# Start-up of the expert scatter (zero rows of the sums, first waits), chunk loop of the tensor engine in stage 2, and the stage 1 position of the rstd step

A Trainium2 kernel in raw Bass, reviewed for correctness before it was run.

## The reference

~~~python
import numpy as np
import jax
import jax.numpy as jnp
def _softmax(x, axis=-1):
    return jax.nn.softmax(x, axis=axis)
def _gelu(x):
    return jax.nn.gelu(x, approximate=True)
def _silu(x):
    return jax.nn.silu(x)
def _sigmoid(x):
    return jax.nn.sigmoid(x)
def _layernorm(x, axis=-1, eps=1e-05):
    m = jnp.mean(x, axis=axis, keepdims=True)
    v = jnp.var(x, axis=axis, keepdims=True)
    return (x - m) / jnp.sqrt(v + eps)
def _scatter_add(tgt, idx, src, axis=0):
    return tgt.at[idx].add(src)
def _segment_sum(src, seg, n):
    return jax.ops.segment_sum(src, seg, n)
kernel_name = 'mk_prb_d1_jaxref_r4_4b6281'
def setup_inputs(seed: int=0):
    np.random.seed(seed)
    _w = jnp.asarray
    def _L0_attn_setup():
        import jax, jax.numpy as jnp
        import numpy as np
        D_MODEL, D_STATE, D_CONV, EXPAND = (512, 16, 4, 2)
        D_INNER = EXPAND * D_MODEL
        DT_RANK = -(-D_MODEL // 16)
        B_SZ, L = (2, 256)
        def _mamba_forward(hidden_states, in_proj_w, conv_w, conv_b, x_proj_w, dt_proj_w, dt_proj_b, A, D, out_proj_w):
            proj = jnp.einsum('bld,ed->ble', hidden_states, in_proj_w)
            x, gate = jnp.split(proj, 2, axis=-1)
            xc = x.transpose(0, 2, 1)
            xc = jax.lax.conv_general_dilated(xc, conv_w[:, None, :], window_strides=(1,), padding=[(D_CONV - 1, 0)], feature_group_count=D_INNER, dimension_numbers=('NCH', 'OIH', 'NCH'))
            xc = jax.nn.silu(xc + conv_b[None, :, None])
            xt = xc.transpose(0, 2, 1)
            ssm = jnp.einsum('bld,ed->ble', xt, x_proj_w)
            ts, Bm, Cm = jnp.split(ssm, [DT_RANK, DT_RANK + D_STATE], axis=-1)
            dt = jnp.einsum('blr,dr->bld', ts, dt_proj_w)
            dt = jax.nn.softplus(dt + dt_proj_b)
            def step(state, inp):
                dt_t, x_t, B_t, C_t = inp
                dA = jnp.exp(dt_t[..., None] * A)
                dBx = dt_t[..., None] * B_t[:, None, :] * x_t[..., None]
                state = state * dA + dBx
                y = jnp.einsum('bds,bs->bd', state, C_t)
                return (state, y)
            xs = (dt.transpose(1, 0, 2), xt.transpose(1, 0, 2), Bm.transpose(1, 0, 2), Cm.transpose(1, 0, 2))
            state0 = jnp.zeros((hidden_states.shape[0], D_INNER, D_STATE), jnp.float32)
            _, ys = jax.lax.scan(step, state0, xs)
            y = ys.transpose(1, 0, 2) + xt * D
            y = y * jax.nn.silu(gate)
            return jnp.einsum('bld,ed->ble', y, out_proj_w)
        key = jax.random.key(seed)
        ks = jax.random.split(key, 10)
        s = 0.02
        return {'hidden_states': jax.random.normal(ks[0], (B_SZ, L, D_MODEL), jnp.float32), 'in_proj_w': jax.random.normal(ks[1], (2 * D_INNER, D_MODEL), jnp.float32) * s, 'conv_w': jax.random.normal(ks[2], (D_INNER, D_CONV), jnp.float32) * 0.1, 'conv_b': jax.random.normal(ks[3], (D_INNER,), jnp.float32) * 0.1, 'x_proj_w': jax.random.normal(ks[4], (DT_RANK + 2 * D_STATE, D_INNER), jnp.float32) * s, 'dt_proj_w': jax.random.normal(ks[5], (D_INNER, DT_RANK), jnp.float32) * s, 'dt_proj_b': jax.random.normal(ks[6], (D_INNER,), jnp.float32) * 0.1 - 4.0, 'A': -jax.random.uniform(ks[7], (D_INNER, D_STATE), jnp.float32, 1.0, 16.0), 'D': jnp.ones((D_INNER,), jnp.float32), 'out_proj_w': jax.random.normal(ks[8], (D_MODEL, D_INNER), jnp.float32) * s}
    _L0_attn_in = _L0_attn_setup()
    def _L0_ffn_setup():
        import jax, jax.numpy as jnp
        import numpy as np
        E, K, H, I = (64, 6, 512, 352)
        NS = 2
        IS = NS * I
        CAP = 64
        T_TOKENS = (1, 256)
        SCALE = 0.02
        def _moe_infer(x, gate_w, w_gate, w_up, w_down):
            T = x.shape[0]
            TK = T * K
            logits = x @ gate_w.T
            scores = jax.nn.softmax(logits, axis=-1)
            topk_w, topk_i = jax.lax.top_k(scores, K)
            flat_i = topk_i.reshape(-1)
            flat_w = topk_w.reshape(-1)
            token_ids = jnp.arange(TK, dtype=jnp.int32) // K
            order = jnp.argsort(flat_i)
            sorted_e = flat_i[order]
            counts = jnp.bincount(flat_i, length=E)
            starts = jnp.concatenate([jnp.zeros((1,), counts.dtype), jnp.cumsum(counts)[:-1]])
            pos_sorted = jnp.arange(TK) - starts[sorted_e]
            pos = jnp.zeros((TK,), jnp.int32).at[order].set(pos_sorted.astype(jnp.int32))
            valid = pos < CAP
            slot = jnp.where(valid, pos, CAP)
            buf = jnp.zeros((E, CAP + 1, H), x.dtype).at[flat_i, slot].set(x[token_ids])
            g = jnp.einsum('ech,ehi->eci', buf, w_gate)
            u = jnp.einsum('ech,ehi->eci', buf, w_up)
            y = jnp.einsum('eci,eih->ech', jax.nn.silu(g) * u, w_down)
            out_slots = y[flat_i, slot] * (flat_w * valid)[:, None]
            return out_slots.reshape(T, K, H).sum(axis=1)
        key = jax.random.key(seed)
        ks = jax.random.split(key, 8)
        f32 = jnp.float32
        return {'hidden_states': jax.random.normal(ks[0], (*T_TOKENS, H), f32), 'gate_w': jax.random.normal(ks[1], (E, H), f32) * SCALE, 'w_gate': jax.random.normal(ks[2], (E, H, I), f32) * SCALE, 'w_up': jax.random.normal(ks[3], (E, H, I), f32) * SCALE, 'w_down': jax.random.normal(ks[4], (E, I, H), f32) * SCALE, 'sw_gate': jax.random.normal(ks[5], (H, IS), f32) * SCALE, 'sw_up': jax.random.normal(ks[6], (H, IS), f32) * SCALE, 'sw_down': jax.random.normal(ks[7], (IS, H), f32) * SCALE}
    _L0_ffn_in = _L0_ffn_setup()
    _d = {'L0_attn_hidden_states': _L0_attn_in['hidden_states'], 'L0_attn_in_proj_w': _L0_attn_in['in_proj_w'], 'L0_attn_conv_w': _L0_attn_in['conv_w'], 'L0_attn_conv_b': _L0_attn_in['conv_b'], 'L0_attn_x_proj_w': _L0_attn_in['x_proj_w'], 'L0_attn_dt_proj_w': _L0_attn_in['dt_proj_w'], 'L0_attn_dt_proj_b': _L0_attn_in['dt_proj_b'], 'L0_attn_A': _L0_attn_in['A'], 'L0_attn_D': _L0_attn_in['D'], 'L0_attn_out_proj_w': _L0_attn_in['out_proj_w'], 'L0_ffn_gate_w': _L0_ffn_in['gate_w'], 'L0_ffn_w_gate': _L0_ffn_in['w_gate'], 'L0_ffn_w_up': _L0_ffn_in['w_up'], 'L0_ffn_w_down': _L0_ffn_in['w_down'], 'L0_ffn_sw_gate': _L0_ffn_in['sw_gate'], 'L0_ffn_sw_up': _L0_ffn_in['sw_up'], 'L0_ffn_sw_down': _L0_ffn_in['sw_down']}
    _x0 = _d['L0_attn_hidden_states']
    _d['L0_attn_hidden_states'] = jax.random.normal(jax.random.fold_in(jax.random.key(seed), 1), (1, 2048, 512), dtype=_x0.dtype)
    del _x0
    return _d
def reference(L0_attn_hidden_states, L0_attn_in_proj_w, L0_attn_conv_w, L0_attn_conv_b, L0_attn_x_proj_w, L0_attn_dt_proj_w, L0_attn_dt_proj_b, L0_attn_A, L0_attn_D, L0_attn_out_proj_w, L0_ffn_gate_w, L0_ffn_w_gate, L0_ffn_w_up, L0_ffn_w_down, L0_ffn_sw_gate, L0_ffn_sw_up, L0_ffn_sw_down):
    def _L0_attn_ref(hidden_states, in_proj_w, conv_w, conv_b, x_proj_w, dt_proj_w, dt_proj_b, A, D, out_proj_w):
        import jax, jax.numpy as jnp
        import numpy as np
        D_MODEL, D_STATE, D_CONV, EXPAND = (512, 16, 4, 2)
        D_INNER = EXPAND * D_MODEL
        DT_RANK = -(-D_MODEL // 16)
        B_SZ, L = (2, 256)
        def _mamba_forward(hidden_states, in_proj_w, conv_w, conv_b, x_proj_w, dt_proj_w, dt_proj_b, A, D, out_proj_w):
            proj = jnp.einsum('bld,ed->ble', hidden_states, in_proj_w)
            x, gate = jnp.split(proj, 2, axis=-1)
            xc = x.transpose(0, 2, 1)
            xc = jax.lax.conv_general_dilated(xc, conv_w[:, None, :], window_strides=(1,), padding=[(D_CONV - 1, 0)], feature_group_count=D_INNER, dimension_numbers=('NCH', 'OIH', 'NCH'))
            xc = jax.nn.silu(xc + conv_b[None, :, None])
            xt = xc.transpose(0, 2, 1)
            ssm = jnp.einsum('bld,ed->ble', xt, x_proj_w)
            ts, Bm, Cm = jnp.split(ssm, [DT_RANK, DT_RANK + D_STATE], axis=-1)
            dt = jnp.einsum('blr,dr->bld', ts, dt_proj_w)
            dt = jax.nn.softplus(dt + dt_proj_b)
            def step(state, inp):
                dt_t, x_t, B_t, C_t = inp
                dA = jnp.exp(dt_t[..., None] * A)
                dBx = dt_t[..., None] * B_t[:, None, :] * x_t[..., None]
                state = state * dA + dBx
                y = jnp.einsum('bds,bs->bd', state, C_t)
                return (state, y)
            xs = (dt.transpose(1, 0, 2), xt.transpose(1, 0, 2), Bm.transpose(1, 0, 2), Cm.transpose(1, 0, 2))
            state0 = jnp.zeros((hidden_states.shape[0], D_INNER, D_STATE), jnp.float32)
            _, ys = jax.lax.scan(step, state0, xs)
            y = ys.transpose(1, 0, 2) + xt * D
            y = y * jax.nn.silu(gate)
            return jnp.einsum('bld,ed->ble', y, out_proj_w)
        return _mamba_forward(hidden_states, in_proj_w, conv_w, conv_b, x_proj_w, dt_proj_w, dt_proj_b, A, D, out_proj_w)
    def _L0_ffn_ref(hidden_states, gate_w, w_gate, w_up, w_down, sw_gate, sw_up, sw_down):
        import jax, jax.numpy as jnp
        import numpy as np
        E, K, H, I = (64, 6, 512, 352)
        NS = 2
        IS = NS * I
        CAP = 64
        T_TOKENS = (1, 256)
        SCALE = 0.02
        def _moe_infer(x, gate_w, w_gate, w_up, w_down):
            T = x.shape[0]
            TK = T * K
            logits = x @ gate_w.T
            scores = jax.nn.softmax(logits, axis=-1)
            topk_w, topk_i = jax.lax.top_k(scores, K)
            flat_i = topk_i.reshape(-1)
            flat_w = topk_w.reshape(-1)
            token_ids = jnp.arange(TK, dtype=jnp.int32) // K
            order = jnp.argsort(flat_i)
            sorted_e = flat_i[order]
            counts = jnp.bincount(flat_i, length=E)
            starts = jnp.concatenate([jnp.zeros((1,), counts.dtype), jnp.cumsum(counts)[:-1]])
            pos_sorted = jnp.arange(TK) - starts[sorted_e]
            pos = jnp.zeros((TK,), jnp.int32).at[order].set(pos_sorted.astype(jnp.int32))
            valid = pos < CAP
            slot = jnp.where(valid, pos, CAP)
            buf = jnp.zeros((E, CAP + 1, H), x.dtype).at[flat_i, slot].set(x[token_ids])
            g = jnp.einsum('ech,ehi->eci', buf, w_gate)
            u = jnp.einsum('ech,ehi->eci', buf, w_up)
            y = jnp.einsum('eci,eih->ech', jax.nn.silu(g) * u, w_down)
            out_slots = y[flat_i, slot] * (flat_w * valid)[:, None]
            return out_slots.reshape(T, K, H).sum(axis=1)
        orig_shape = hidden_states.shape
        x = hidden_states.reshape(-1, orig_shape[-1])
        y = _moe_infer(x, gate_w, w_gate, w_up, w_down).reshape(orig_shape)
        shared = jax.nn.silu(hidden_states @ sw_gate) * (hidden_states @ sw_up) @ sw_down
        return y + shared
    x = L0_attn_hidden_states
    xn = _layernorm(x, axis=-1)
    x = x + _L0_attn_ref(xn, L0_attn_in_proj_w, L0_attn_conv_w, L0_attn_conv_b, L0_attn_x_proj_w, L0_attn_dt_proj_w, L0_attn_dt_proj_b, L0_attn_A, L0_attn_D, L0_attn_out_proj_w) + _L0_ffn_ref(xn, L0_ffn_gate_w, L0_ffn_w_gate, L0_ffn_w_up, L0_ffn_w_down, L0_ffn_sw_gate, L0_ffn_sw_up, L0_ffn_sw_down)
    return x
_drawn_inputs = setup_inputs
def setup_inputs(seed=0):
    import zlib
    import numpy as np
    out = dict(_drawn_inputs(seed))
    spreads = {'L0_attn_D': (1.0, 0.2)}
    factors = {}
    for name, (base, spread) in spreads.items():
        noise = np.random.default_rng([zlib.crc32(name.encode()), seed]).standard_normal(out[name].shape)
        drawn = base * np.exp(spread * noise) if base else spread * noise
        out[name] = jnp.asarray(drawn.astype(out[name].dtype))
    for name, factor in factors.items():
        out[name] = (out[name] * factor).astype(out[name].dtype)
    return out
~~~

## The kernel before

This version passed the check below.

Parts that the change does not touch are left out, as marked.

~~~python
from contextlib import ExitStack
import concourse.bass as bass
from concourse import mybir
F32 = mybir.dt.float32
I32 = mybir.dt.int32
U32 = mybir.dt.uint32
F32R = mybir.dt.float32r
ALU = mybir.AluOpType
ACT = mybir.ActivationFunctionType
AX = mybir.AxisListType.X
P = 128
T, H = 2048, 512
KH = H // P
CH = 512
NCH = T // CH
TJ = CH // P
DI, NS, RANK, TAPS = 1024, 16, 32, 4
ND = DI // P
STEPS = NCH * ND
E, TOPK, CAP, I = 64, 6, 64, 352
NP = E // 2
ISH = 704
NI = (ISH + P - 1) // P
ITAIL = ISH - (NI - 1) * P
IK = [(0, 128), (128, 128), (256, 96)]
XS = H + E
ROWS = T + CAP
GS = 2
NG = NS // GS
EPS = 1e-5
HD = P // 2
NB = 4
DB = P // NB
NM = NS // NB
JD = 4
BTC = JD * NS
GATHER_AT, SCATTER_AT = 0, 4
DT_AT, GATE_AT, HH_AT = 1, 3, 5
WEIGHT_AT, SOFTPLUS_AT, SILU_AT, DT_COPY_AT, DIAG_AT = 2, 3, 4, 5, 6
X_LO_AT, X_HI_AT = 4, 5
NBUF = 4
assert NP == STEPS
def stage1(nc, io, keep):
    with ExitStack() as ctx:
        def sb(name, shape, dt=F32):
            return ctx.enter_context(nc.sbuf_tensor(name, shape, dt))
        def ps(name, shape):
            return ctx.enter_context(nc.psum_tensor(name, shape, F32))
        def sem(name):
            return ctx.enter_context(nc.semaphore(name))
# ... lines 51 to 76 left out
        with ExitStack() as own:
            eioi = own.enter_context(nc.sbuf_tensor("expert_iota_i", [P, TJ, E], I32))
# ... lines 79 to 82 left out
        sioi = sb("slot_iota_i", [E, CAP], I32)
        sio = sb("slot_iota", [E, CAP])
        eq = tile_in.wu[:, :, :, :].rearrange("p a k i -> p (a k i)")[:, 0:TOPK * TJ * E].rearrange("p (k n) -> p k n", k=TOPK)
        wu_flat = tile_in.wu[:, :, :, :].rearrange("p a k i -> p (a k i)")
        zl0, r0 = (wu_flat[:, TOPK * TJ * E + n * CH:TOPK * TJ * E + (n + 1) * CH] for n in range(2))
        val = sb("rank_if_chosen", [P, TJ, E])
        V = sb("rank_candidates", [E, CAP + CH])
        lst = sb("slot_rank", [E, CAP])
        lt1 = sb("slot_tmp1", [E, CAP])
        lt2 = sb("slot_tmp2", [E, CAP])
        lidx = sb("slot_token", [E, CAP])
        lid2 = sb("slot_token_pairs", [NP, 2 * CAP])
        lid2s = sb("slot_token_sums", [NP, 2 * CAP])
        xr = sb("conv_in", [P, ND, CH + TAPS - 1])
        xt = sb("conv_out", [P, ND, CH])
# ... lines 98 to 109 left out
        s_var, s_rstd, s_xn = sem("var_ready"), sem("rstd_ready"), sem("xn_ready")
        s_xT, s_xnT = sem("xT_in_psum"), sem("xnT_ready")
        s_lps, s_lT, s_lg = sem("logitsT_in_psum"), sem("logitsT_ready"), sem("logits_in_psum")
        s_sh, s_ex, s_sc = sem("shift_ready"), sem("exp_ready"), sem("scores_ready")
        s_val, s_vps, s_V, s_list = sem("rank_ready"), sem("rankT_in_psum"), sem("rankT_ready"), sem("chunk_searched")
        s_in, s_acc, s_conv, s_xt = sem("in_proj_in_psum"), sem("conv_first_tap"), sem("conv_done"), sem("conv_out_ready")
        s_sps, s_ssm = sem("ssm_in_psum"), sem("ssm_ready")
        s_xns, s_xts, s_bcs = sem("xn_stored"), sem("xt_stored"), sem("bc_stored")
        s_whi, s_wlo, s_xhi, s_xlo = (sem(f"{n}_in_ready") for n in ("w_hi", "w_lo", "x_hi", "x_lo"))
        s_win = [sem(f"w_in_loaded{n}") for n in range(3)]
        s_zps, s_sz, s_szs = sem("gate_in_psum"), sem("silu_gate_ready"), [sem(f"silu_gate_stored{b}") for b in range(2)]
        s_z, s_zd = sem("zeros_set"), sem("zeros_stored")
        s_dve, s_halo = sem("vector_chain"), sem("halo_moved")
        s_dt0ps, s_z0, s_dt0, s_spread = sem("first_dt_in_psum"), sem("first_softplus_parts"), sem("first_dt_ready"), sem("first_dt_spread")
        s_lid, s_lps2, s_idx = sem("lists_ready"), sem("lists_in_psum"), sem("lists_stored")
        s_xTs, s_btps, s_bt = sem("xnT_stored"), sem("BT_in_psum"), sem("BT_ready")
        order = [("x", 0), ("x", 1)]
        for d in range(2, ND):
            order += [("x", d)] + ([("gate", d - 2)] if d - 2 < ND // 2 else [])
        order += [("gate", d) for d in range(ND // 2, ND)]
        w_cut = (0, ND // 2, ND + ND // 2, 2 * ND)
        RSTD_AT, RANKS_TURN, X_TURN, SEARCHES, PER_CHUNK = 11, 12, 12, CAP // 16, (T // P) // (NCH - 1)
        bank = {tile: n % 2 for n, tile in enumerate(order)}
        XT_CUT = 5
        xt_v = io["xt_d"][0:STEPS].rearrange("(c d) p t -> c p d t", d=ND)
        xn_v = io["xn_d"][0:T, :].rearrange("(c j p) h -> c p j h", p=P, j=TJ)
        block = ctx.enter_context(nc.Block())
        @block.sync
        def _(sp):
            def load_x(c):
                if c > 0:
                    sp.wait_ge(s_x, 16 * c)
                sp.dma_start(x[:, TJ * c:TJ * c + TJ, :], io["x"][c * CH:(c + 1) * CH, :].rearrange("(j p) h -> p j h", p=P)).then_inc(s_x, 16)
            load_x(0)
            sp.dma_start(wgate[:, :, :], io["w_router"]).then_inc(s_w, 16)
            sp.dma_start(wxp[:, :, :], io["w_x_proj"]).then_inc(s_w, 16)
            sp.dma_start(cw[:, :, :], io["conv_w"]).then_inc(s_w, 16)
            sp.dma_start(cb[:, :], io["conv_b"]).then_inc(s_w, 16)
            for n in range(3):
                sp.dma_start(win[:, w_cut[n]:w_cut[n + 1], :], io["w_in"][:, w_cut[n]:w_cut[n + 1], :]).then_inc(s_win[n], 16)
            for c in range(1, NCH):
                load_x(c)
            sp.wait_ge(s_z, 1)
            sp.dma_start(io["xn_d"][T:ROWS, :], zero[0:CAP, :]).then_inc(s_zd, 16)
            def clear_sums(n):
                rows = slice(n * P, (n + 1) * P)
                for a in range(2):
                    sp.dma_start(io["moe"][a * ROWS:(a + 1) * ROWS, :][rows, :], zero[:, 0:H]).then_inc(s_zd, 16)
            def store_gates(c, tiles):
                for d in tiles:
                    sp.wait_ge(s_sz, ND * c + d + 1)
                    sp.dma_start(io["sz_d"][ND * c + d], sz[:, d % 2, :]).then_inc(s_szs[d % 2], 16)
            for c in range(NCH):
                sp.wait_ge(s_xnT, c + 1)
                sp.dma_start(io["xnT_d"][c], xnT[:, :, :]).then_inc(s_xTs, 16)
                store_gates(c, range(1))
                sp.wait_ge(s_sc, c + 1)
                sp.dma_start(xn_v[c], xs[:, :, :]).then_inc(s_xns, 16)
                store_gates(c, range(1, ND // 2))
# ... lines 169 to 178 left out
                for h in range(2):
                    for d in (ND // 2 + 2 * h, ND // 2 + 2 * h + 1):
                        store_gates(c, range(d, d + 1))
                        if c == NCH - 1:
                            sp.wait_ge(s_wlo, 2 * ND * c + X_TURN)
                            for a in range(2 * (d - ND // 2), 2 * (d - ND // 2) + 2):
                                keep["load_C"](sp, 0, a)
# ... lines 186 to 219 left out
        def _(pool):
# ... lines 221 to 227 left out
            pool.iota(tioi[:, :], [[-P, NCH * TJ]], base=T, channel_multiplier=-1).then_inc(s_const, 1)
            pool.iota(sioi[:, :], [[1, CAP]], base=0, channel_multiplier=0).then_inc(s_const, 1)
            pool.memset(BT[:, NCH * BTC:], 0.0).then_inc(keep["s_sel"], 1)
            pool.wait_ge(s_const, 1)
# ... lines 232 to 243 left out
            def first_diagonals(k):
                pool.wait_ge(s_bt, 1)
                pool.wait_ge(s_xn, 2 * TJ)
                pool.tensor_tensor(diag[:, k, :].rearrange("p (a r) -> p a r", a=ND), sel[:, :].unsqueeze(1).to_broadcast([P, ND, HD]),
                                   BT[:, k * ND:k * ND + ND].unsqueeze(2).to_broadcast([P, ND, HD]), ALU.mult).then_inc(keep["s_diag"], 1)
            def first_dt():
                pool.wait_ge(s_z0, 4)
# ... lines 251 to 272 left out
        def _(dve):
# ... lines 274 to 315 left out
            def scores(c):
# ... lines 317 to 320 left out
                settled()
                dve.tensor_tensor(xs[:, :, H:XS], ex[:, :, :], rs[:, :].unsqueeze(2).to_broadcast([P, TJ, E]), ALU.mult).then_inc(s_sc, 1)
                dve.wait_ge(s_sc, c + 1)
                for j in range(TJ):
                    chain(dve.max(m8[:, j, :], xs[:, j, H:XS]))
# ... lines 326 to 341 left out
            def search(c, part):
# ... lines 343 to 350 left out
                if part == SEARCHES - 1 and c < NCH - 1:
                    settled()
                    dve.tensor_copy(V[:, 0:CAP], lst[:, :]).then_inc(s_list, 1)
            settled()
            ln_stats(0)
# ... lines 356 to 393 left out
            settled()
            dve.tensor_copy(lid2[:, 0:CAP], lidx[0:NP, :]).then_inc(s_lid, 1)
            dve.tensor_copy(lid2[:, CAP:2 * CAP], lidx[NP:E, :]).then_inc(s_lid, 1)
            dve.tensor_copy(lid2s[:, 0:CAP], lidx[0:NP, :]).then_inc(s_lid, 1)
            dve.tensor_scalar(lid2s[:, CAP:2 * CAP], lidx[NP:E, :], float(ROWS), None, ALU.add).then_inc(s_lid, 1)
            dve.wait_ge(s_lps2, 1)
            dve.tensor_copy(gidx[:, 0:NP], pL_gather).then_inc(s_idx, 1)
# ... lines 401 to 405 left out
        def _(act):
# ... lines 407 to 416 left out
            def take_xT(c):
                act.wait_ge(s_xT, c + 1)
                if c > 0:
                    act.wait_ge(s_xTs, 16 * c)
# ... lines 421 to 437 left out
            def take_V(c):
                act.wait_ge(s_vps, c + 1)
                if c > 0:
                    act.wait_ge(s_list, c)
                act.activation(V[:, CAP:], pV, ACT.Copy).then_inc(s_V, 1)
            def take_BT(c):
                act.wait_ge(s_btps, c + 1)
# ... lines 445 to 509 left out
        def _(pe):
            pe.wait_ge(s_ident, 2)
            def turn_x(c):
# ... lines 513 to 516 left out
                for j in range(TJ):
                    pe.wait_ge(s_xn, TJ * c + (j + 1))
                    for k in range(KH):
                        ins = pe.transpose(pT[:, k, j * P:(j + 1) * P], xs[:, j, k * P:(k + 1) * P], ident[:, :])
                ins.then_inc(s_xT, 1)
            def token_halves(c, w, src, kinds, s_each, s_done):
                for k in range(kinds):
# ... lines 524 to 596 left out
def stages2and3(nc, io, keep):
    with ExitStack() as ctx:
        def sb(name, shape, dt=F32):
            return ctx.enter_context(nc.sbuf_tensor(name, shape, dt))
        def ps(name, shape):
            return ctx.enter_context(nc.psum_tensor(name, shape, F32))
        def sem(name):
            return ctx.enter_context(nc.semaphore(name))
# ... lines 605 to 607 left out
        wdt, ts, xa = tile_in.wdt, tile_in.ts, tile_in.xa
        s_par, s_xa, s_wdt, s_diag, s_C = keep["s_par"], tile_in.s_xa, tile_in.s_wdt, keep["s_diag"], keep["s_C"]
        wg, wu, s_wg, s_wu = tile_in.wg, tile_in.wu, tile_in.s_wg, tile_in.s_wu
        gb, yo, si = (keep[n] for n in ("gated", "expert_y", "scatter_rows"))
        s_gst, s_sc = keep["s_gst"], keep["s_sc"]
        wd = sb("w_down_pair", [P, 2, len(IK), H])
        rows2 = sb("step_rows", [P, 2 * TJ, CH])
# ... lines 615 to 617 left out
        with ExitStack() as own:
            dtr1 = own.enter_context(nc.sbuf_tensor("dt_blocks_odd", [P, NB, CH], F32))
            dA = own.enter_context(nc.sbuf_tensor("dA", [P, NBUF, GS, CH], F32))
        wparts1 = sb("shared_w_parts_odd", [P, 2 * 2, KH, P], F32R)
        dtr, wparts, dtx = [keep["dtr0"], dtr1], [keep["wparts0"], wparts1], keep["dtx"][:, :]
        kparts = sb("out_operand_parts", [P, 2 * 4, CH], F32R)
        hb = sb("state", [P, NBUF, GS, CH])
        hc = [sb("h_times_C", [P, NB, GS, CH])[:, :, :, :], Cb[:, ND:, :].rearrange("p (b s) t -> p b s t", s=GS)]
        carry = sb("state_carry", [P, ND + STEPS, NS])
        xg = sb("tokens_of_pair", [P, XS])
        sg = sb("sigmoid_g", [P, I])
        hh = sb("expert_h", [P, I])
        wsc = sb("score_of_slot", [P, STEPS + 2])
        gi = sb("gather_rows", [P, 2], I32)
        pB = ps("p_dBx", [P, 2, GS * CH])
        pY = ps("p_y", [P, CH])
        pG, pU = ps("p_g", [P, CH]), ps("p_u", [P, CH])
        pM = ps("p_dt", [P, CH])
        s_wd = sem("w_down_loaded")
        s_xg = sem("tokens_gathered")
        s_yz = sem("zero_rows_set")
        s_gi, s_si = sem("gather_rows_set"), sem("scatter_rows_set")
        s_dtps, s_za, s_zr, s_ze, s_zl, s_dt, s_dtc = (
            sem("dt_in_psum"), sem("dt_abs_ready"), sem("dt_relu_ready"), sem("dt_exp_ready"), sem("dt_ln_ready"),
            sem("dt_ready"), sem("dt_copied"))
        s_dtr = [sem(f"dt_block{b}_loaded") for b in range(NB)]
        s_dtx, s_dxTps, s_dxT = sem("dtx_ready"), sem("dtxT_in_psum"), [sem(f"dtxT_ready{h}") for h in range(2)]
        s_bps, s_dA, s_scan, s_hc, s_sum, s_cry = (sem("dBx_in_psum"), sem("dA_ready"), sem("scan_done"), sem("hc_ready"),
                                                   sem("hc_summed"), sem("carry_saved"))
        s_se, s_hg = sem("sigmoid_parts"), sem("silu_g_ready")
        s_xTps, s_xT, s_gps, s_ups, s_sg, s_hh, s_hTps, s_hT, s_yps, s_yo = (
            sem("tokensT_in_psum"), sem("tokensT_ready"),
            sem("expert_g_in_psum"), sem("expert_u_in_psum"), sem("sigmoid_g_ready"), sem("h_ready"), sem("hT_in_psum"), sem("hT_ready"),
            sem("expert_y_in_psum"), sem("expert_y_ready"))
        s_past = sem("wait_passed2")
        s_sz, s_xD, s_g, s_c0 = sem("silu_gate_loaded"), sem("x_times_D_ready"), sem("gated_ready"), sem("buffers_cleared")
        CLEARED = 7
        shared = [w[:, :, :, :].rearrange("p a k i -> p (a k i)").rearrange("p (k i) -> p k i", i=ISH) for w in (wg, wu)]
        xT = xc = keep["C"]
        xp = [keep["x_parts"][:, KH * n:KH * n + KH, :] for n in range(2)]
# ... lines 658 to 663 left out
        pGs, pUs = ([pB[:, b, n * CH:(n + 1) * CH] for b in range(2)] for n in range(2))
        pO = [pY, pG, pU, pM]
        rows = [min(P, ISH - m * P) for m in range(NI)]
        NK = ND + NI
# ... lines 668 to 680 left out
        x_v = io["x"].rearrange(tok, p=P, j=TJ)
        ma_v, mb_v = (io["moe"][a * ROWS:a * ROWS + T, :].rearrange(tok, p=P, j=TJ) for a in range(2))
        out_v = io["out"].rearrange("(c j p) h -> c j p h", p=P, j=TJ)
        g_v = io["g_d"][1:STEPS + 1].rearrange("(c d) p t -> c p d t", d=ND)
        block = ctx.enter_context(nc.Block())
        @block.sync
        def _(sp):
# ... lines 688 to 700 left out
            for i in range(STEPS):
# ... lines 702 to 705 left out
                else:
                    sp.sem_inc(s_wdt, 32)
                sp.wait_ge(s_gps, i + 2)
                if i + 1 < STEPS:
                    tile_in.load_gate(sp, i + 1)
                else:
                    sp.dma_start(wg[:, :, :, :].rearrange("p a k i -> p (a k i)"), io["sw_gate"]).then_inc(s_w3[0], 16)
                sp.wait_ge(s_hc, NG * ND * c + 5)
                if c + 1 < NCH:
# ... lines 715 to 722 left out
                sp.dma_start(io["g_d"][i], gb[:, 1 - i % 2, :]).then_inc(s_gst, 16)
                sp.wait_ge(s_ups, i + 2)
                if i + 1 < STEPS:
                    tile_in.load_up(sp, i + 1)
                else:
                    sp.dma_start(wu[:, :, :, :].rearrange("p a k i -> p (a k i)"), io["sw_up"]).then_inc(s_w3[1], 16)
                sp.wait_ge(s_sum, 2 * i + 3)
                if i + 2 < STEPS:
# ... lines 731 to 748 left out
            for b in range(NB):
                sp.wait_ge(s_dtr[b], 16 * NB * STEPS)
            sp.wait_ge(s_sc, 16 * (STEPS + 4))
            for b in range(2):
                sp.sem_inc(s_st[b], 16)
# ... lines 754 to 774 left out
        def _(pool):
# ... lines 776 to 778 left out
                pool.wait_ge(s_gi, n + 1)
                pool.sem_inc(s_past, 1)
                pool.indirect_dma_start(xg[:, :], None, io["xn_d"],
                                        bass.IndirectOffsetOnAxis(ap=gi[:, u:u + 1].bitcast(U32), axis=0)).then_inc(s_xg, 16)
            def scatter_rows(n, u):
                pool.wait_ge(s_sc, 16 * n + 16)
                pool.tensor_copy(si[:, u:u + 1], sidx[:, n - 1:n] if isinstance(n, int) else sidx[:, bass.ds(n - 1, 1)]).then_inc(s_si, 1)
            def scatter(n, u):
                pool.wait_ge(s_yo, n + 1)
                pool.wait_ge(s_sc, 16 * n + 32)
                pool.wait_ge(s_si, n + 1)
                pool.sem_inc(s_past, 1)
                pool.indirect_dma_start(io["moe"], bass.IndirectOffsetOnAxis(ap=si[:, u:u + 1].bitcast(U32), axis=0),
                                        yo[:, u, :], None, compute_op=ALU.add).then_inc(s_sc, 16)
            gather_rows(0, 0)
            gather(0, 0)
            for t in (hh[:, :], wsc[:, :], sz):
                pool.memset(t, 0.0).then_inc(s_c0, 1)
            pool.memset(yo[:, :, :], 0.0).then_inc(s_yz, 1)
            pool.iota(si[:, :], [[0, 2]], base=T, channel_multiplier=1).then_inc(s_si, 1)
            pool.wait_ge(s_yz, 1)
            for a in range(2):
                pool.dma_start(io["moe"][a * ROWS + T:(a + 1) * ROWS, :], yo[0:CAP, 0, :]).then_inc(s_sc, 16)
            with pool.Fori(0, NCH // 2) as cc:
                for cp in range(2):
                    c = 2 * cc + cp
                    with pool.Fori(0, ND // 2) as j:
                        for u in range(2):
                            i = ND * c + (2 * j + u)
                            pool.wait_ge(s_C, 32 * ND * c + 32 * ND)
                            for g in range(NG):
                                m, b, q = g // NB, g % NB, g % NBUF
                                if g == GATHER_AT:
                                    gather_rows(i + 1, 1 - u)
                                if g == SCATTER_AT:
                                    scatter_rows(i + 1, 1 - u)
                                pool.wait_ge(s_sum, 2 * i + (m + 1))
                                pool.wait_ge(s_scan, NG * i + (g + 5))
                                pool.tensor_tensor(hc[m][:, b, :, :], hb[:, q, :, :],
                                                   Cb[:, NM * cp + GS * m:NM * cp + GS * m + GS, :], ALU.mult).then_inc(s_hc, 1)
                                if g == GATHER_AT:
                                    pool.wait_ge(s_xT, i + 1)
                                    gather(i + 1, 1 - u)
                                if g == SCATTER_AT:
# ... lines 823 to 826 left out
            pool.sem_inc(s_base, 1)
            with pool.Fori(0, NCH) as c:
                pool.wait_ge(s_xc, 48 * c + 48)
                pool.wait_ge(s_gu, NI * c + 1)
# ... lines 831 to 838 left out
        def _(dve):
            dve.sem_inc(s_scan, 4)
            for t in (carry[:, :, :], hb[:, :, :, CH - 1], pY[:, :], pG[:, :]):
                dve.memset(t, 0.0).then_inc(s_c0, 1)
            dve.wait_ge(s_par, 48)
# ... lines 844 to 862 left out
            for c in range(NCH):
                with dve.Fori(0, ND // 2) as j:
                    for u in range(2):
                        i = ND * c + (2 * j + u)
                        for g in range(NG):
# ... lines 868 to 887 left out
                            if g == HH_AT:
                                dve.wait_ge(s_sg, i + 1)
                                dve.wait_ge(s_hTps, i + 1)
                                dve.tensor_tensor(hh[:, :], sg[:, :], pG[:, 0:I], ALU.mult).then_inc(s_hg, 1)
                            if g == HH_AT + 1:
                                dve.wait_ge(s_ups, i + 2)
                                dve.wait_ge(s_hg, i + 1)
                                dve.tensor_tensor(hh[:, :], hh[:, :], pU[:, 0:I], ALU.mult).then_inc(s_hh, 1)
            dve.sem_inc(s_res, 1)
            dve.sem_inc(s_hs, 2)
# ... lines 898 to 912 left out
            def shared_and_out(c, last):
# ... lines 914 to 924 left out
                for j in range(TJ):
# ... lines 926 to 930 left out
                    dve.tensor_tensor(res[:, j % 2, :], xc[:, bass.ds(TJ * c + j, 1), :].rearrange("p a h -> p (a h)"), pO[j][:, :], ALU.add).then_inc(s_res, 1)
            with dve.Fori(0, NCH - 1) as c:
                shared_and_out(c, False)
            with dve.Fori(NCH - 1, NCH) as c:
                shared_and_out(c, True)
        @block.scalar
        def _(act):
# ... lines 938 to 959 left out
            def take_dtxT(n, part, used):
                act.wait_ge(s_dxTps, n + 1)
                if used is not None:
                    act.wait_ge(s_bps, used)
                own = slice(part * HD, part * HD + HD)
                act.activation(dtxT.rearrange("p (j d) -> p j d", j=JD)[:, :, own],
                               pM[:, :].rearrange("p (j d) -> p j d", j=JD)[:, :, own], ACT.Copy).then_inc(s_dxT[part], 1)
            def weight_outputs(n, u):
                col = wsc[:, n:n + 1] if isinstance(n, int) else wsc[:, bass.ds(n, 1)]
                act.wait_ge(s_yps, n + 1)
                act.wait_ge(s_sc, 16 * n + 16)
                act.activation(yo[:, u, :], pG[:, :], ACT.Copy, scale=col).then_inc(s_yo, 1)
            def take_hT(n):
                act.wait_ge(s_hTps, n + 1)
                act.activation(rows2[:, 7, 0:len(IK) * P], pU[:, 0:len(IK) * P], ACT.Copy).then_inc(s_hT, 1)
            for s_first in (s_za, s_zr, s_ze, s_zl, s_dtc):
                act.sem_inc(s_first, 1)
            take_dtxT(0, 0, None)
            act.wait_ge(s_c0, CLEARED)
            act.wait_ge(s_sc, 32)
            def steps(c, cp, j):
                    for u in range(2):
                        i = ND * c + (2 * j + u)
                        d = 2 * j + u
                        for g in range(NG):
                            q, b = g % NBUF, g % NB
                            row, at = (i + (ND - 1), g + NG - NBUF) if g < NBUF else (i + ND, g - NBUF)
                            act.wait_ge(s_scan, NG * i + (g + 1))
                            act.activation(carry[:, bass.ds(row, 1), GS * at:GS * at + GS].rearrange("p a b -> p (a b)"),
                                           hb[:, q, :, CH - 1], ACT.Copy).then_inc(s_cry, 1)
                            if g < NB:
                                act.wait_ge(s_dtr[g], 16 * NB * i + 16 * NB)
                            for s in range(GS):
                                ins = act.activation(dA[:, q, s, :], dtr[u][:, b, :], ACT.Exp,
                                                     scale=A[:, bass.ds(d, 1), GS * g + s:GS * g + s + 1].rearrange("p a b -> p (a b)"))
                            ins.then_inc(s_dA, 1)
                            if g == 0:
                                act.wait_ge(s_sum, 2 * i + 1)
# ... lines 998 to 1001 left out
                            if g == WEIGHT_AT:
                                weight_outputs(i, u)
                                act.wait_ge(s_xTps, i + 1)
                                for a in range(2):
                                    r = slice(CAP * a, CAP * a + CAP)
                                    act.activation(wsc[r, bass.ds(i + 2, 1)], xg[r, bass.ds(i + (H + NP * a), 1)], ACT.Copy)
                                act.activation(rows2[:, 6, :], pU[:, :], ACT.Copy).then_inc(s_xT, 1)
                            if g == SOFTPLUS_AT:
                                softplus_parts(i + 1, d + 1)
# ... lines 1011 to 1013 left out
                            if g == SILU_AT:
                                act.wait_ge(s_gps, i + 2)
                                act.activation(sg[:, :], pG[:, 0:I], ACT.Exp, scale=-1.0).then_inc(s_se, 1)
                            if g == SILU_AT + 1:
                                take_hT(i)
# ... lines 1019 to 1026 left out
                            if g == DIAG_AT and c < NCH - 1:
                                for a in range(ND):
                                    ins = act.activation(
                                        diag[:, bass.ds(d + ND * (1 - cp), 1), a * HD:a * HD + HD].rearrange("p x r -> p (x r)"), sel[:, :],
                                        ACT.Copy, scale=BT[:, bass.ds(BTC * c + (BTC + ND * d + a), 1)])
                                ins.then_inc(s_diag, 1)
                            if g == NG - 1:
                                take_dtxT(i + 1, 0, NG * i + 7)
# ... lines 1035 to 1087 left out
        def _(pe):
# ... lines 1089 to 1092 left out
            pe.wait_ge(keep["s_sel"], 3)
            def dt_proj(n):
                pe.wait_ge(s_wdt, 32 * n + 32)
                pe.matmul(pM[:, :], wdt[:, :], ts[:, :], start=True, stop=True).then_inc(s_dtps, 1)
            def tokens_T(n):
                pe.wait_ge(s_xg, 16 * n + 16)
                xgk = xg[:, 0:H].rearrange("s (p k) -> s k p", k=KH)
                for k in range(KH):
                    ins = pe.transpose(pU[:, k * P:(k + 1) * P], xgk[:, k, :], ident[:, :])
                ins.then_inc(s_xTps, 1)
            def dtx_T(n):
                pe.wait_ge(s_dtx, n + 1)
                pe.wait_ge(s_dtc, n + 1)
                for j in range(JD):
                    ins = pe.transpose(pM[:, j * P:(j + 1) * P], dtx[:, j * P:(j + 1) * P], ident[:, :])
                ins.then_inc(s_dxTps, 1)
            def gate_or_up(pX, w, ks, s_done):
                for k in ks:
                    for a in range(2):
# ... lines 1112 to 1115 left out
            def transpose_h(n):
                pe.wait_ge(s_hh, n + 1)
                for m, (at, k) in enumerate(IK):
                    ins = pe.transpose(pU[0:k, m * P:(m + 1) * P], hh[:, at:at + k], ident[:, :])
                ins.then_inc(s_hTps, 1)
            def down(n):
                pe.wait_ge(s_hT, n + 1)
                pe.wait_ge(s_wd, 16 * len(IK) * (n + 1))
                for m, (at, k) in enumerate(IK):
                    for a in range(2):
                        r = slice(CAP * a, CAP * a + CAP)
                        ins = pe.matmul(pG[r, :], hT[0:k, m, r], wd[0:k, a, m, :], start=m == 0, stop=m == len(IK) - 1)
                ins.then_inc(s_yps, 1)
            def dBx(i, cp, g):
                pe.wait_ge(s_scan, NG * i + (g + 3))
                pe.sem_inc(s_past, 1)
                m, b = g // NB, g % NB
                out = pB[:, g % 2, :].rearrange("p (i j r s) -> p i j s r", i=2, j=JD, s=GS)
                for j in range(JD):
                    for half in range(2):
                        k = slice(HD * half, HD * half + HD)
                        for p in range(NB):
                            at = (p % 2 * NM + GS * m) * HD
                            ins = pe.matmul(out[DB * p:DB * p + DB, half, j, :, :], dtxT[k, j * P + DB * b:j * P + DB * b + DB],
                                            diag[k, ND * cp + 2 * j + p // 2, at:at + GS * HD].rearrange("k (s r) -> k s r", s=GS),
                                            start=True, stop=True)
                ins.then_inc(s_bps, 1)
            def skip(i):
                pe.wait_ge(s_g, i + 1)
                pe.wait_ge(s_xD, i + 1)
                for b in range(NB):
                    own = slice(DB * b, DB * b + DB)
                    pe.matmul(pY[own, :], ident[:, own], xD, start=True, stop=False, skip_group_check=True)
            def sum_states(i, m, steps_ago):
                pe.wait_ge(s_hc, NG * i + (NB * m + 8 - NG * steps_ago))
                for s in range(GS):
                    for b in range(NB):
                        ins = pe.matmul(pY[DB * b:DB * b + DB, :], sel4[:, :], hc[m][:, b, s, :],
                                        start=False, stop=m == 1 and s == GS - 1, skip_group_check=True)
                ins.then_inc(s_sum, 1)
            pe.sem_inc(s_dtps, 1)
            dtx_T(0)
            pe.wait_ge(s_c0, CLEARED)
            with pe.Fori(0, NCH // 2) as cc:
                for cp in range(2):
                    c = 2 * cc + cp
                    with pe.Fori(0, ND) as d:
                        i = ND * c + d
                        pe.wait_ge(s_diag, ND * c + ND)
                        pe.wait_ge(s_dxT[0], i + 1)
                        dBx(i, cp, 0)
                        pe.wait_ge(s_hh, i + 1)
                        tokens_T(i)
                        pe.wait_ge(s_dxT[1], i + 1)
                        dt_proj(i + 1)
                        dBx(i, cp, 1)
                        pe.wait_ge(s_xT, i + 1)
                        pe.wait_ge(s_yo, i + 1)
                        pe.wait_ge(s_wg, 16 * i + 16)
                        gate_or_up(pG, wg, range(KH), s_gps)
                        dBx(i, cp, 2)
                        sum_states(i, 1, 1)
                        transpose_h(i)
                        dBx(i, cp, 3)
                        pe.wait_ge(s_hT, i + 1)
                        pe.wait_ge(s_wu, 16 * i + 16)
                        gate_or_up(pU, wu, range(KH // 2), s_ups)
                        dBx(i, cp, 4)
                        gate_or_up(pU, wu, range(KH // 2, KH), s_ups)
                        dtx_T(i + 1)
                        dBx(i, cp, 5)
                        skip(i)
                        dBx(i, cp, 6)
                        sum_states(i, 0, 0)
                        dBx(i, cp, 7)
                        pe.wait_ge(s_hg, i + 1)
                        down(i)
            pe.sem_inc(s_kused, 2)
            def shared_tile(c, m):
                n = rows[m]
                pe.wait_ge(s_hs, NI * c + (m + 1))
                for a, pX in enumerate((pGs, pUs)):
                    pe.wait_ge(s_wlo, 2 * NI * c + (2 * m + a + 1))
                    pe.sem_inc(s_past, 1)
                    parts = [(w, x, k) for w, x in ((1, 0), (0, 1), (0, 0)) for k in range(KH)]
                    for at, (w, x, k) in enumerate(parts):
                        ins = pe.matmul(pX[m % 2][0:n, :], w_parts(w, m, a)[:, k, :], xp[x][:, k, :],
                                        start=at == 0, stop=at == len(parts) - 1)
                ins.then_inc(s_gu, 1)
            def out_tiles(c):
                pe.wait_ge(s_res, TJ * c + 1)
                for k in range(NK):
                    pe.wait_ge(s_klo, 2 * NK * c + (2 * k + 2))
                    pe.sem_inc(s_past, 1)
                    for j in range(TJ):
# ... lines 1211 to 1218 left out
            shared_tile(0, 0)
            sum_states(STEPS, 1, 1)
            transpose_h(STEPS)
            pe.wait_ge(s_scan, NG * STEPS + 4)
            shared_tile(0, 1)
            pe.wait_ge(s_yo, STEPS + 1)
            down(STEPS)
            for m in range(2, NI):
                shared_tile(0, m)
            pe.wait_ge(s_g, STEPS + 1)
            pe.wait_ge(s_yo, STEPS + 2)
            pe.wait_ge(s_dxT[0], STEPS + 1)
            out_tiles(0)
            with pe.Fori(1, NCH) as c:
                pe.wait_ge(s_xlo, KH * c + KH)
                pe.sem_inc(s_past, 1)
# ... lines 1235 to 1237 left out
class TileInputs:
    def __init__(self, nc, io, ctx):
        sb = lambda name, shape: ctx.enter_context(nc.sbuf_tensor(name, shape, F32))
# ... lines 1241 to 1246 left out
        self.s_wg = ctx.enter_context(nc.semaphore("w_gate_loaded"))
        self.s_wu = ctx.enter_context(nc.semaphore("w_up_loaded"))
        self.s_xa = ctx.enter_context(nc.semaphore("xt_for_dtx_loaded"))
        self.s_wdt = ctx.enter_context(nc.semaphore("dt_operands_loaded"))
    def load_xa(self, sp, i):
        sp.dma_start(self.xa[:, i % 2, :], self.io["xt_d"][i]).then_inc(self.s_xa, 16)
    def load_gate(self, sp, i):
        sp.dma_start(self.wg[:, :, :, :], self.io["w_gate"].rearrange("n a (p k) i -> n p a k i", k=KH)[i]).then_inc(self.s_wg, 16)
    def load_up(self, sp, i):
        sp.dma_start(self.wu[:, :, :, :], self.io["w_up"].rearrange("n a (p k) i -> n p a k i", k=KH)[i]).then_inc(self.s_wu, 16)
    def load_dt(self, sp, i):
        sp.dma_start(self.wdt[:, :], self.io["w_dt"][i % ND]).then_inc(self.s_wdt, 16)
        sp.dma_start(self.ts[:, :], self.io["ts_d"][i // ND]).then_inc(self.s_wdt, 16)
def layer_kernel(nc, io):
    with ExitStack() as ctx:
        sb = lambda name, shape, dt=F32: ctx.enter_context(nc.sbuf_tensor(name, shape, dt))
        sem = lambda name: ctx.enter_context(nc.semaphore(name))
        with ExitStack() as own:
            dtr0 = own.enter_context(nc.sbuf_tensor("dt_blocks_even", [P, NB, CH], F32))
            diag = own.enter_context(nc.sbuf_tensor("B_diagonals", [P, 2 * ND, CH], F32))
# ... lines 1267 to 1304 left out
        with ExitStack() as first:
            keep["ssm"] = first.enter_context(nc.sbuf_tensor("x_proj_out", [2 * E, CH // 2], F32))
# ... lines 1307 to 1313 left out
def kernel(**inputs):
# ... lines 1315 to 1344 left out
    io = {k: nc.dram_tensor(f"in_{k}", a.shape, F32, kind="ExternalInput").ap() for k, a in arrays.items()}
    for name, shape in (("xn_d", (ROWS, XS)), ("moe", (2 * ROWS, H)), ("xt_d", (STEPS, P, CH)), ("sz_d", (STEPS, P, CH)),
                        ("g_d", (STEPS + 1, P, CH)), ("bc_d", (2 * NS, T)), ("ts_d", (NCH, RANK, CH)),
                        ("xnT_d", (NCH, P, KH, CH))):
        io[name] = nc.dram_tensor(name, shape, F32, kind="Internal").ap()
    io["out"] = nc.dram_tensor("out", (T, H), F32, kind="ExternalOutput").ap()
# ... lines 1351 to 1354 left out
~~~

## The change

The change shortens the start of stages 2 and 3. The spare rows of `moe` are now filled by copying rows that stage 1 already zeroed, so the memset of the expert output buffer, its semaphore, and ScalarE's start-up wait for the two fills are dropped. The tensor engine's chunk loop becomes a Python loop with one hardware loop per chunk, so the chunk number and diagonal parity are constants. In stage 1 the next chunk's rstd step moves one tile later.

~~~diff
--- before.py
+++ after.py
@@ -127,9 +127,9 @@
         for d in range(2, ND):
             order += [("x", d)] + ([("gate", d - 2)] if d - 2 < ND // 2 else [])
         order += [("gate", d) for d in range(ND // 2, ND)]
         w_cut = (0, ND // 2, ND + ND // 2, 2 * ND)
-        RSTD_AT, RANKS_TURN, X_TURN, SEARCHES, PER_CHUNK = 11, 12, 12, CAP // 16, (T // P) // (NCH - 1)
+        RSTD_AT, RANKS_TURN, X_TURN, SEARCHES, PER_CHUNK = 12, 12, 12, CAP // 16, (T // P) // (NCH - 1)
         bank = {tile: n % 2 for n, tile in enumerate(order)}
         XT_CUT = 5
         xt_v = io["xt_d"][0:STEPS].rearrange("(c d) p t -> c p d t", d=ND)
         xn_v = io["xn_d"][0:T, :].rearrange("(c j p) h -> c p j h", p=P, j=TJ)
@@ -634,9 +634,8 @@
         pG, pU = ps("p_g", [P, CH]), ps("p_u", [P, CH])
         pM = ps("p_dt", [P, CH])
         s_wd = sem("w_down_loaded")
         s_xg = sem("tokens_gathered")
-        s_yz = sem("zero_rows_set")
         s_gi, s_si = sem("gather_rows_set"), sem("scatter_rows_set")
         s_dtps, s_za, s_zr, s_ze, s_zl, s_dt, s_dtc = (
             sem("dt_in_psum"), sem("dt_abs_ready"), sem("dt_relu_ready"), sem("dt_exp_ready"), sem("dt_ln_ready"),
             sem("dt_ready"), sem("dt_copied"))
@@ -793,13 +792,11 @@
             gather_rows(0, 0)
             gather(0, 0)
             for t in (hh[:, :], wsc[:, :], sz):
                 pool.memset(t, 0.0).then_inc(s_c0, 1)
-            pool.memset(yo[:, :, :], 0.0).then_inc(s_yz, 1)
             pool.iota(si[:, :], [[0, 2]], base=T, channel_multiplier=1).then_inc(s_si, 1)
-            pool.wait_ge(s_yz, 1)
             for a in range(2):
-                pool.dma_start(io["moe"][a * ROWS + T:(a + 1) * ROWS, :], yo[0:CAP, 0, :]).then_inc(s_sc, 16)
+                pool.dma_start(io["moe"][a * ROWS + T:(a + 1) * ROWS, :], io["moe"][a * ROWS:a * ROWS + CAP, :]).then_inc(s_sc, 16)
             with pool.Fori(0, NCH // 2) as cc:
                 for cp in range(2):
                     c = 2 * cc + cp
                     with pool.Fori(0, ND // 2) as j:
@@ -975,9 +972,8 @@
             for s_first in (s_za, s_zr, s_ze, s_zl, s_dtc):
                 act.sem_inc(s_first, 1)
             take_dtxT(0, 0, None)
             act.wait_ge(s_c0, CLEARED)
-            act.wait_ge(s_sc, 32)
             def steps(c, cp, j):
                     for u in range(2):
                         i = ND * c + (2 * j + u)
                         d = 2 * j + u
@@ -1155,42 +1151,41 @@
                 ins.then_inc(s_sum, 1)
             pe.sem_inc(s_dtps, 1)
             dtx_T(0)
             pe.wait_ge(s_c0, CLEARED)
-            with pe.Fori(0, NCH // 2) as cc:
-                for cp in range(2):
-                    c = 2 * cc + cp
-                    with pe.Fori(0, ND) as d:
-                        i = ND * c + d
-                        pe.wait_ge(s_diag, ND * c + ND)
-                        pe.wait_ge(s_dxT[0], i + 1)
-                        dBx(i, cp, 0)
-                        pe.wait_ge(s_hh, i + 1)
-                        tokens_T(i)
-                        pe.wait_ge(s_dxT[1], i + 1)
-                        dt_proj(i + 1)
-                        dBx(i, cp, 1)
-                        pe.wait_ge(s_xT, i + 1)
-                        pe.wait_ge(s_yo, i + 1)
-                        pe.wait_ge(s_wg, 16 * i + 16)
-                        gate_or_up(pG, wg, range(KH), s_gps)
-                        dBx(i, cp, 2)
-                        sum_states(i, 1, 1)
-                        transpose_h(i)
-                        dBx(i, cp, 3)
-                        pe.wait_ge(s_hT, i + 1)
-                        pe.wait_ge(s_wu, 16 * i + 16)
-                        gate_or_up(pU, wu, range(KH // 2), s_ups)
-                        dBx(i, cp, 4)
-                        gate_or_up(pU, wu, range(KH // 2, KH), s_ups)
-                        dtx_T(i + 1)
-                        dBx(i, cp, 5)
-                        skip(i)
-                        dBx(i, cp, 6)
-                        sum_states(i, 0, 0)
-                        dBx(i, cp, 7)
-                        pe.wait_ge(s_hg, i + 1)
-                        down(i)
+            for c in range(NCH):
+                cp = c % 2
+                with pe.Fori(0, ND) as d:
+                    i = ND * c + d
+                    pe.wait_ge(s_diag, ND * c + ND)
+                    pe.wait_ge(s_dxT[0], i + 1)
+                    dBx(i, cp, 0)
+                    pe.wait_ge(s_hh, i + 1)
+                    tokens_T(i)
+                    pe.wait_ge(s_dxT[1], i + 1)
+                    dt_proj(i + 1)
+                    dBx(i, cp, 1)
+                    pe.wait_ge(s_xT, i + 1)
+                    pe.wait_ge(s_yo, i + 1)
+                    pe.wait_ge(s_wg, 16 * i + 16)
+                    gate_or_up(pG, wg, range(KH), s_gps)
+                    dBx(i, cp, 2)
+                    sum_states(i, 1, 1)
+                    transpose_h(i)
+                    dBx(i, cp, 3)
+                    pe.wait_ge(s_hT, i + 1)
+                    pe.wait_ge(s_wu, 16 * i + 16)
+                    gate_or_up(pU, wu, range(KH // 2), s_ups)
+                    dBx(i, cp, 4)
+                    gate_or_up(pU, wu, range(KH // 2, KH), s_ups)
+                    dtx_T(i + 1)
+                    dBx(i, cp, 5)
+                    skip(i)
+                    dBx(i, cp, 6)
+                    sum_states(i, 0, 0)
+                    dBx(i, cp, 7)
+                    pe.wait_ge(s_hg, i + 1)
+                    down(i)
             pe.sem_inc(s_kused, 2)
             def shared_tile(c, m):
                 n = rows[m]
                 pe.wait_ge(s_hs, NI * c + (m + 1))
~~~

## The check

The check is the build for the chip, then a run in the instruction-level simulator with its race detector on. The run must end, and the outputs must be finite and agree with the reference within bounds. The ways it can end:

A. it passes
B. a data race: two accesses to the same memory (SBUF, PSUM or DRAM) that nothing orders, a PSUM bank conflict among them
C. a semaphore race: a wait that different increments can meet, or an increment or clear that is not ordered with a wait and can change what the wait sees
D. deadlock or hang: instructions wait on each other for ever, whether the build finds the cycle, the simulator stops, or the run times out
E. NaN or inf turns up in an output or on the way
F. wrong values: finite, but they differ from the reference by more than the check allows
G. a read of memory that was never written or still holds another tile's data, or an access out of bounds
H. the build refuses the kernel: no space, an operand or instruction that the hardware rules do not allow, or a check of the builder such as low-precision accumulation
I. the chip stops the program with an error

## The review, before the run

**Zero rows.** The fill now reads `io["moe"][a * ROWS:a * ROWS + CAP, :]`. `clear_sums(0)` writes those rows from `zero`, for both halves. `s_zd` belongs to stage 1, so those stores should be waited for before that block ends, although the wait is in lines not shown. Source and destination do not overlap. The first scatter-add waits for `16 * n + 32`, which is both fills complete, so it can neither overtake the copy nor change its source.

**`yo` without its memset.** `weight_outputs` writes all of `yo[:, u, :]` before `s_yo` releases the scatter. Step 0 computes `pG * wsc`. Both are cleared under `s_c0`, which still counts three Pool and four VectorE memsets, matching `CLEARED = 7`. The fills no longer read `yo`, so removing ScalarE's wait for 32 opens no data hazard. Reuse is also covered: n=2 waits for 48, which means scatter 0 has finished reading `yo[:, 0]`.

**Counts on `s_sc`.** The two fills bring it to 32. Scatter n waits for 16n+32 and adds 16, and the final wait is `16 * (STEPS + 4)`. The totals are unchanged.

**Which increments meet each wait on `s_sc`.** Pool issues both fills back to back on `s_sc`, with no wait between them. Pool's own first wait is `scatter_rows(1, ...)`, for 32, which only both fills can reach. ScalarE's first wait is now in `weight_outputs(0, 0)`: `act.wait_ge(s_sc, 16 * n + 16)`, which is 16.

With two increments of 16 in flight, that 16 can come from the first fill, the second, or a mixture of their engines' completions. The Trainium skill's page "DMA: Bandwidth & Descriptors" says that DMAs on one queue do not complete in order, and that two in flight on one semaphore can satisfy a lower threshold together.

Previously `act.wait_ge(s_sc, 32)` came first, so the later wait for 16 was already settled. Nothing visible replaces it. ScalarE's earlier waits shown are on `s_dxTps`, `s_c0`, `s_scan`, `s_dtr`, `s_sum` and `s_yps`, and none of those descends from completion of the fills. Pool does not wait for 32 until its own g=4, after ScalarE's g=2 position.

The rest of the kernel avoids this form. `load_x` waits for `16 * c` before each new load on `s_x`, although the destinations are disjoint. `s_szs`, `s_win` and `s_dtr` are split into several semaphores, and each scatter waits for its predecessor. For n=1 and above the waits are unambiguous: 32 needs both fills, and each later increment is issued only after the previous total.

**Tensor engine loop.** `cp = c % 2` and `i = ND * c + d` give the same 32 steps and the same diagonal halves as `2 * cc + cp`. The order of waits, matmuls and increments in the body is unchanged. VectorE already uses a Python chunk loop around a hardware loop. This is safe.

**`RSTD_AT` from 11 to 12.** It now equals `X_TURN`, where the next chunk's x is probably transposed. If ScalarE at turn 12 first waits for a projection tile that the tensor engine issues after `turn_x`, the engines would wait on each other. The uses are in lines left out, so some risk of a hang remains.

**Numerics and build.** No arithmetic or operand shape changes. The new copy is a plain float32 DRAM-to-DRAM DMA on Pool.

The least trusted place is ScalarE's wait for `s_sc` at 16 in step 0, with both fills outstanding. It harms no data, but a detector that checks semaphores should reject it.

Chances: A 23%, B 4%, C 60%, D 8%, E 1%, F 1%, G 1%, H 1%, I 1%.

Forecast: C

## The result

The version failed with a semaphore race.

~~~text
SemaphoreRace: Activation (I-6579) waits for semaphore $110 scattered >= 16, which can be met by Pool (I-3940) (incremented it to 16) and also by Pool (I-3941) (incremented it to 32): on hardware the wait may pass after either.
~~~

## The repair

A later version passed the same check. Against the failing version:

~~~diff
--- before.py
+++ after.py
@@ -263,18 +263,22 @@
                     w_lo(c, n)
                     if c < NCH - 1 and n == RSTD_AT:
                         rstds(c + 1)
                     if c == NCH - 1 and n == 1:
                         first_dt()
                     if c == NCH - 1 and 2 <= n < 2 + ND:
                         first_diagonals(n - 2)
                 if c < NCH - 1:
                     x_lo(c + 1)
+            pool.wait_ge(s_zd, 16 * (1 + 2 * T // P))
+            for a in range(2):
+                pool.dma_start(io["moe"][a * ROWS + T:(a + 1) * ROWS, :], io["moe"][a * ROWS:a * ROWS + CAP, :]).then_inc(keep["s_sc"], 16)
+                pool.wait_ge(keep["s_sc"], 16 * a + 16)
         @block.vector
         def _(dve):
             dve.memset(xr[:, :, CH:CH + TAPS - 1], 0.0).then_inc(s_conv, ND)
             dve.memset(V[:, :], 0.0).then_inc(s_dve, 1)
             dve.wait_ge(s_const, 4)
             dve.tensor_copy(eio[:, :, :], eioi[:, :, :]).then_inc(s_dve, 1)
             dve.tensor_copy(tio[:, :], tioi[:, :]).then_inc(s_dve, 1)
             dve.tensor_copy(sio[:, :], sioi[:, :]).then_inc(s_dve, 1)
             done = [4]
@@ -788,20 +792,18 @@
                 pool.wait_ge(s_si, n + 1)
                 pool.sem_inc(s_past, 1)
                 pool.indirect_dma_start(io["moe"], bass.IndirectOffsetOnAxis(ap=si[:, u:u + 1].bitcast(U32), axis=0),
                                         yo[:, u, :], None, compute_op=ALU.add).then_inc(s_sc, 16)
             gather_rows(0, 0)
             gather(0, 0)
             for t in (hh[:, :], wsc[:, :], sz):
                 pool.memset(t, 0.0).then_inc(s_c0, 1)
             pool.iota(si[:, :], [[0, 2]], base=T, channel_multiplier=1).then_inc(s_si, 1)
-            for a in range(2):
-                pool.dma_start(io["moe"][a * ROWS + T:(a + 1) * ROWS, :], io["moe"][a * ROWS:a * ROWS + CAP, :]).then_inc(s_sc, 16)
             with pool.Fori(0, NCH // 2) as cc:
                 for cp in range(2):
                     c = 2 * cc + cp
                     with pool.Fori(0, ND // 2) as j:
                         for u in range(2):
                             i = ND * c + (2 * j + u)
                             pool.wait_ge(s_C, 32 * ND * c + 32 * ND)
                             for g in range(NG):
                                 m, b, q = g // NB, g % NB, g % NBUF
~~~

## Which parts matter

Each of these was run through the same check:

- only the part of the repair at lines 272 to 272 (from `@block.vector`) of the failing version: failed with a data race ("RaceCondition: Single-core race (core 0) / READ(moe) without proper synchronization with prior op WRITE(moe) that updates scattered to 48, but this READ only waited on scattered >= 32. Both are SDMA packets (numbered per (queue, engine) ring, over the whole run, in the order their producers registered them): prior is packets on SWDGE queue 0 (qPoolDynamic) engines 0,1,2,3,4,5,6,7,8,9,10,11,12,13,14,15 (#3 on engine 0); current is packet #6 on SWDGE queue 0 (qPoolDynamic) engine 0: same ring (engine 0), but no packet from #3 up to (not including) #6 carri")
- only the part of the repair at lines 797 to 798 (from `for a in range(2):`) of the failing version: deadlocked ("DeadlockException: Deadlock detected! / simulate(): machine quiescent with 6 timeline(s) still parked — deadlock: /   core 0 I-12295: parked on DeviceAcquire { device: Engine { engine: DVE, component: WAIT_STAGE }, role: OTHER, parts: DeviceParts { mask: 65535, mode: 0 } }")

## Why

**The fault.** Pool issues both fills of the spare `moe` rows in one Python loop: `pool.dma_start(... io["moe"][a * ROWS:a * ROWS + CAP, :]).then_inc(s_sc, 16)`. No wait stands between them. Their increments take `s_sc` to 16 and then to 32. These fit the two consecutive Pool instructions of the message, I-3940 and I-3941.

ScalarE's first shown wait on that semaphore is in `weight_outputs(0, 0)`: `act.wait_ge(s_sc, 16 * n + 16)`, which is 16 for n=0. Both increments can be outstanding at that point, so either can meet a wait for 16. That is the message's wording.

The version before the change issued its two fills unseparated too. It also had `act.wait_ge(s_sc, 32)` ahead of ScalarE's loop. Only both fills together reach 32, so the later wait for 16 was already settled. The change deletes that line. What is left in front of ScalarE's loop is `act.wait_ge(s_c0, CLEARED)`. Pool's share of `s_c0` comes from memsets placed before the fills, so it says nothing of their completion.

**The repair.** The fills move to the end of Pool's stage 1 program, each followed by `pool.wait_ge(keep["s_sc"], 16 * a + 16)`. The second fill is issued only after the first has brought the semaphore to 16, and Pool goes on only at 32. A wait for 16 now has one increment that decides it, as the later scatters already had. This cures the ambiguity in the protocol and does not merely hide it.

The line `pool.wait_ge(s_zd, 16 * (1 + 2 * T // P))` waits for 16 × 33 = 528: one store to the `xn_d` tail and 32 clears of `moe`. It makes the earlier copy read rows that have been zeroed. It is what the move needs, and it does not concern the wait for 16.

**The runs of parts.** Both parts are needed together.

- With only the stage 1 part, there are four fills. The first two already take `s_sc` to 32, and the first of the old pair takes it to 48. Scatter 0 waits for `16 * n + 32` = 32, which is already met, and its accumulate reads rows from T on while that third fill writes them. That fits the message "updates scattered to 48, but this READ only waited on scattered >= 32".
- With only the removal, no fill exists. ScalarE waits for `s_sc` at 16 before the activation that increments `s_yo`. Scatter 0, later in the chain, needs both `s_yo` at 1 and `s_sc` at 32, and only scatters would still raise `s_sc`. So neither that activation nor scatter 0 can start. The printed line names a parked VectorE instruction, and which of its waits that is cannot be told.

**What has nothing to do with it.** `RSTD_AT`, the tensor engine's chunk loop, and the removal of the `yo` memset with `s_yz` all stay in the version that passes. The deletion of ScalarE's wait for 32 did expose the ambiguity, but it stays too: with the fills serialised and finished earlier, that version passes.

**Not settled.** Whether the wait between the fills alone, left in stage 2, would satisfy the check is not run. Restoring `act.wait_ge(s_sc, 32)` in the failing version is also not run. The source line of I-6579 is inferred from its threshold.

## On a chip

By the code, no harm to data is shown: for step 0 no earlier scatter reads `yo`, the new fills do not read it either, and scatter 0 still waits for 32, which only both fills reach. The Trainium skill's page "DMA: Bandwidth & Descriptors" does warn that two DMAs in flight on one semaphore can pass a lower threshold early, but here that threshold guards nothing at n=0. No chip run is shown.

## The review in hindsight

The review was right, and for the cause the tool reports. The deciding step was to list which increments can meet each wait on `s_sc`, instead of stopping at the unchanged totals. It set ScalarE's first remaining wait, "`act.wait_ge(s_sc, 16 * n + 16)`, which is 16", against two unseparated increments of 16. It then saw that the deleted wait for 32 had settled that threshold: "Previously `act.wait_ge(s_sc, 32)` came first".

It also checked that ScalarE's other visible waits do not descend from completion of the fills. It kept the two questions apart: the fills no longer read `yo`, so no data hazard opened, yet the semaphore protocol was broken. Its doubt about `RSTD_AT` was marked as resting on lines left out, and the passing version keeps that value. No real flaw.

## What to carry to other kernels

When a wait is deleted because the data it protected is gone, look for later waits on the same semaphore with a lower threshold that it had settled. List every increment that can be outstanding at each wait. Two DMAs issued back to back on one semaphore make the lower value ambiguous unless something earlier, such as a wait for the total, has settled it, and equal totals do not show it. When increments move to another place, remove the old ones in the same step: here keeping both copies raced, and having neither copy deadlocked.
